# A change to a kernel

A Trainium2 kernel in Tile. Each change is traced through the code before it is run; then its result is given, and at the end why.

## The kernel

This version passes the check below. Parts that the changes do not touch are left out, as marked.

~~~python
from contextlib import ExitStack
import concourse.bass as bass
import concourse.tile as tile
from concourse import mybir
from concourse.bass import ds
from concourse.bass_isa import ReduceOp
from concourse.masks import make_identity
from concourse._compat import with_exitstack
F32 = mybir.dt.float32
F16 = mybir.dt.float16
BF16 = mybir.dt.bfloat16
I32 = mybir.dt.int32
U16 = mybir.dt.uint16
U32 = mybir.dt.uint32
AF = mybir.ActivationFunctionType
ALU = mybir.AluOpType
AX = mybir.AxisListType
PSUM = bass.MemoryType.PSUM
# ... lines 19 to 22 left out
def gnn_ffn_kernel(
    ctx: ExitStack,
    tc: tile.TileContext,
    x: bass.AP,
    src: bass.AP,
    dst: bass.AP,
    gW1: bass.AP,
    ga_src1: bass.AP,
    ga_dst1: bass.AP,
    gb1: bass.AP,
    gW2: bass.AP,
    ga_src2: bass.AP,
    ga_dst2: bass.AP,
    gb2: bass.AP,
    Wqkv: bass.AP,
    Wproj: bass.AP,
    Wrouter: bass.AP,
    W1: bass.AP,
    W2: bass.AP,
    ln1_g: bass.AP,
    ln1_b: bass.AP,
    ln2_g: bass.AP,
    ln2_b: bass.AP,
    out: bass.AP,
):
    nc = tc.nc
    N, D = x.shape
    E = src.shape[0]
    P = 128
    T = 125
    NT = N // T
    DC = D // P
    DH = D // 2
    H, HD = 12, 64
    NE = Wrouter.shape[1]
    FF = W1.shape[2]
    FC = FF // P
    HW = D + 2
    EC = E // T
    EB = 3
    SL = 64
    NP = N // 2
# ... lines 65 to 70 stand in the diff
    NCK = len(BANKS)
    CW = -(-N // NCK)
# ... lines 73 to 82 stand in the diff
    nc.vector.memset(eps, EPS)
    iota8 = const.tile([T, NE], F32, name="iota8")
    nc.gpsimd.iota(iota8, pattern=[[1, NE]], base=0, channel_multiplier=0,
                   allow_small_or_imprecise_dtypes=True)
    def load_big_weight(w, name):
        t = wpool.tile([P, DC, D], F32, tag="w", name=name)
        nc.sync.dma_start(t, w.rearrange("(c p) f -> p c f", p=P))
        return t
    def ln_stats(row):
        st = small.tile([T, 2, 6], F32, tag="st", name="st")
        for s in range(2):
            nc.vector.bn_stats(st[:, s, :], row[:, s * DH:(s + 1) * DH])
        mv = small.tile([T, 2], F32, tag="mv", name="mv")
        nc.vector.bn_aggr(mv, st.rearrange("p a b -> p (a b)"))
        sd = small.tile([T, 1], F32, tag="sd", name="sd")
        nc.scalar.activation(sd, mv[:, 1:2], AF.Sqrt, bias=eps[:T])
        rstd = small.tile([T, 1], F32, tag="rstd", name="rstd")
        nc.vector.reciprocal(rstd, sd)
        return mv[:, 0:1], rstd
    def ln_apply(o, row, mean, rstd):
        nc.vector.tensor_scalar(o, row, mean, rstd, ALU.subtract, ALU.mult)
    def transpose_rows(psum, row, evict):
        for c0 in range(0, DC, 3):
            pt = psum.tile([P, 4, P], F32, tag="tr", name="ptr")
# ... lines 107 to 112 stand in the diff
                tc.tile_pool(name="onehot", bufs=2) as op, \
                tc.tile_pool(name="gwork", bufs=2) as gp, \
                tc.tile_pool(name="epc", bufs=2, space=PSUM) as epc, \
                tc.tile_pool(name="gpt0", bufs=2, space=PSUM) as gpt, \
                tc.tile_pool(name="gpo0", bufs=2, space=PSUM) as gpo:
            ri = ep.tile([T, 2, EC], I32, name="ri")
            nc.sync.dma_start(ri[:, 0, :], dst.rearrange("(p e) -> p e", p=T))
            nc.scalar.dma_start(ri[:, 1, :], src.rearrange("(p e) -> p e", p=T))
            gw = load_big_weight(gW1, "gw1")
            rf = ep.tile([T, 2, EC], F32, name="rf")
            nc.vector.tensor_copy(rf, ri)
            key = ep.tile([T, EC], F32, name="key")
            nc.vector.scalar_tensor_tensor(key, rf[:, 0, :], float(N), rf[:, 1, :], op0=ALU.mult, op1=ALU.add)
            tail = ep.tile([1, SL], F32, name="tail")
            nc.vector.memset(tail, 2.0 * N * N)
            nc.scalar.dma_start(keys[E:E + SL].rearrange("(o e) -> o e", o=1), tail)
            nc.sync.dma_start(keys[0:E].rearrange("(p e) -> p e", p=T), key)
            ones = ep.tile([P, EC], F32, name="ones")
            nc.gpsimd.memset(ones, 1.0)
            node = ep.tile([T, NT], F32, name="node")
            nc.gpsimd.iota(node, pattern=[[T, NT]], base=0, channel_multiplier=1,
                           allow_small_or_imprecise_dtypes=True)
            nc.vector.tensor_scalar(node, node, float(N), None, ALU.mult)
            iota = ep.tile([P, N], F16, name="iota")
            nc.gpsimd.iota(iota, pattern=[[1, N]], base=0, channel_multiplier=0,
                           allow_small_or_imprecise_dtypes=True)
            lane = ep.tile([P, P, PG], BF16, name="lane")
            nc.gpsimd.iota(lane, pattern=[[1, P], [0, PG]], base=0, channel_multiplier=0,
                           allow_small_or_imprecise_dtypes=True)
            upto = ep.tile([P, NT], BF16, name="upto")
            nc.gpsimd.iota(upto, pattern=[[1, NT]], base=1, channel_multiplier=0,
                           allow_small_or_imprecise_dtypes=True)
            ohj = ep.tile([P, NP, 2, NT], BF16, name="ohj")
            nc.gpsimd.memset(ohj, 0.0)
            pf = gpt.tile([P, 4, P], F32, tag="tr", name="pf")
            nc.tensor.transpose(pf[:T, 0, :T], key[:, 0:1].to_broadcast([T, T]), ident[:T, :T])
            heads = ep.tile([T, T], F32, name="heads")
            nc.vector.tensor_copy(heads, pf[:T, 0, :T])
            junk = ep.tile([T, EC], F32, name="junk")
            row = ep.tile([T, NT], F32, name="row")
            for t in range(NT):
                nc.vector.scalar_tensor_tensor(junk[:, :T], heads, node[:, t:t + 1], ones[:T, :T],
                                               op0=ALU.is_lt, op1=ALU.mult, accum_out=row[:, t:t + 1])
            nc.vector.tensor_scalar(row, row, -1.0, 0.0, ALU.add, ALU.max)
            at = ep.tile([T, 2, NT], I32, name="at0")
            nc.vector.tensor_copy(at[:, 0, :], row)
            place = ep.tile([T, NT], F32, name="place")
            for t in range(NT):
                kr = op.tile([T, EC], F32, tag="kr", name="kr", bufs=3)
                nc.gpsimd.indirect_dma_start(
                    out=kr, out_offset=None, in_=keys[0:E].rearrange("(p e) -> p e", p=T),
                    in_offset=bass.IndirectOffsetOnAxis(ap=at[:, 0, t:t + 1], axis=0))
                nc.vector.scalar_tensor_tensor(junk, kr, node[:, t:t + 1], ones[:T, :],
                                               op0=ALU.is_lt, op1=ALU.mult, accum_out=place[:, t:t + 1])
            nc.vector.scalar_tensor_tensor(place, row, float(EC), place, op0=ALU.mult, op1=ALU.add)
            nc.vector.tensor_copy(at[:, 1, :], place)
            win = ep.tile([T, NT, SL], F32, name="win")
            for t in range(NT):
                kw = op.tile([T, SL], F32, tag="kw", name="kw", bufs=3)
                nc.gpsimd.indirect_dma_start(
                    out=kw, out_offset=None, in_=keys.rearrange("(e o) -> e o", o=1),
                    in_offset=bass.IndirectOffsetOnAxis(ap=at[:, 1, t:t + 1], axis=0))
                nc.vector.tensor_scalar(win[:, t, :], kw, node[:, t:t + 1], None, ALU.subtract)
# ... lines 176 to 179 left out
            nc.vector.scalar_tensor_tensor(ge, wf, float(N), ge, op0=ALU.is_lt, op1=ALU.mult,
                                           accum_out=found)
            pf = gpt.tile([P, 4, P], F32, tag="tr", name="psum")
            nc.tensor.matmul(pf[:, 0, 0:1], ones[:T, :P], found, start=True, stop=True)
            good = ep.tile([P, 1], F32, name="good")
            nc.vector.tensor_scalar(good, pf[:, 0, 0:1], float(E), None, ALU.is_equal)
            turns = ep.tile([1, 1], I32, name="turns")
            nc.vector.tensor_scalar(turns, good[0:1], -float(EC // EB), float(EC // EB), ALU.mult, ALU.add)
            lt = ep.tile([P, NP], F32, name="lt")
            for u0 in range(0, NT // 2, 4):
                n = min(4, NT // 2 - u0)
                pt = gpt.tile([P, 4, P], F32, tag="tr", name="pl")
                for u in range(u0, u0 + n):
                    nc.tensor.transpose(pt[:, u - u0, :T], win[:, 2 * u:2 * u + 2, :].rearrange("p t s -> p (t s)"),
                                        ident[:T, :T])
                nc.vector.tensor_copy(lt[:, u0 * T:(u0 + n) * T].rearrange("p (u q) -> p u q", q=T), pt[:, :n, :T])
# ... lines 196 to 207 left out
            for g in range(NP // PG):
                oh = op.tile([P, P, PG], BF16, tag="ohp", name="ohp")
# ... lines 210 to 217 left out
                u, q0 = divmod(g * PG, T)
                o = cnt[:, :, 2 * u * T:2 * (u + 1) * T].rearrange("p j (i q) -> p q i j", i=2)
                nc.scalar.copy(o[:, q0:q0 + PG], pc[:T, :, :, :])
            def evict_to(xT, t, func=None):
                def evict(c0, n, pt):
                    o = xT[:, c0:c0 + n, t * T:(t + 1) * T]
                    if func is not None:
                        nc.scalar.activation(o, pt[:, :n, :T], func)
                    elif c0 == 0:
                        nc.scalar.copy(o, pt[:, :n, :T])
                    else:
                        nc.vector.tensor_copy(o, pt[:, :n, :T])
                return evict
            xT = big.tile([P, DC, N], F32, tag="A", name="xnT")
            for t in range(NT):
                xn = gp.tile([T, D], F32, tag="row", name="xn", bufs=4)
                eng = nc.sync if t % 2 == 0 else nc.scalar
                eng.dma_start(xn, x[t * T:(t + 1) * T, :])
                mean, rstd = ln_stats(xn)
                ln_apply(xn, xn, mean, rstd)
                transpose_rows(gpt, xn, evict_to(xT, t))
            def project(xT, w):
                h = big.tile([T, NT, HW], F32, tag="B", name="h")
                nc.vector.memset(h[:, :, D:D + 1], 1.0)
                for t in range(NT):
                    po = gpo.tile([T, 2, 512], F32, tag="po", name="ph")
# ... lines 244 to 252 left out
            with tc.For_i(0, times, 1) as g:
# ... lines 254 to 260 left out
                for j in range(NT):
                    for c, w in BANKS:
                        pc = gpo.tile([T, 2, 512], F32, tag="po", name="pcs")
# ... lines 264 to 266 left out
                        nc.vector.tensor_tensor(cnt[:, j, c:c + w], cnt[:, j, c:c + w], pc[:, 0, :w], ALU.add)
            for t in range(NT):
                d = cnt[:, t, t * T:(t + 1) * T]
                nc.vector.tensor_tensor(d, d, ident[:T, :T], ALU.add)
        with tc.tile_pool(name="gwork", bufs=2) as gp, \
                tc.tile_pool(name="gvec", bufs=1) as gv, \
                tc.tile_pool(name="gpo", bufs=2, space=PSUM) as gpo, \
                tc.tile_pool(name="gpt", bufs=3, space=PSUM) as gpt:
            def columns_to_rows(cols, o):
                for t0 in range(0, NT, 4):
                    n = min(4, NT - t0)
                    pt = gpt.tile([P, 4, P], F32, tag="tr", name="pes")
                    for t in range(t0, t0 + n):
                        nc.tensor.transpose(pt[:T, t - t0, :T], cols[:, t:t + 1].to_broadcast([T, T]),
                                            ident[:T, :T])
                    nc.vector.tensor_copy(o[:, t0 * T:(t0 + n) * T].rearrange("p (a b) -> p a b", b=T),
                                          pt[:T, :n, :T])
            def gat_layer(layer, h, a_src, a_dst, b):
                vec = gv.tile([T, 3, D], F32, tag="vec", name=f"vec{layer}")
                for i, a in enumerate((a_src, a_dst, b)):
                    nc.scalar.dma_start(vec[:, i, :], bass.AP(tensor=a.tensor, offset=a.offset,
                                                              ap=[[0, T], [1, D]]))
                es = gv.tile([T, 2, NT], F32, tag="es", name=f"es{layer}")
                most = gv.tile([T, N], F32, tag="most", name=f"most{layer}")
                for t in range(NT):
                    for i in range(2):
                        scr = gp.tile([T, D], F32, tag="row", name="scr")
                        nc.vector.scalar_tensor_tensor(scr, h[:, t, :D], 1.0, vec[:, i, :],
                                                       op0=ALU.mult, op1=ALU.mult,
                                                       accum_out=es[:, i, t:t + 1])
                    am = gp.tile([T, N], F32, tag="am", name="am")
                    nc.gpsimd.tensor_scalar(am, cnt[:, t, :], 0.0, -BIG, ALU.is_equal, ALU.mult)
                    if t == 0:
                        nc.vector.tensor_scalar(most, am, es[:, 0, t:t + 1], None, ALU.add)
                    else:
                        nc.vector.scalar_tensor_tensor(most, am, es[:, 0, t:t + 1], most,
                                                       op0=ALU.add, op1=ALU.max)
                mx = gv.tile([T, NT], F32, tag="mx", name="mx")
                for t0 in range(0, NT, 4):
                    n = min(4, NT - t0)
                    pt = gpt.tile([P, 4, P], F32, tag="tr", name="pmx")
                    for t in range(t0, t0 + n):
                        nc.tensor.transpose(pt[:T, t - t0, :T], most[:, t * T:(t + 1) * T], ident[:T, :T])
                    nc.vector.tensor_reduce(mx[:, t0:t0 + n], pt[:T, :n, :T], AX.X, ALU.max)
                ed = es[:, 1, :]
                nc.vector.tensor_add(mx, mx, ed)
                nc.vector.scalar_tensor_tensor(mx, mx, SLOPE, mx, op0=ALU.mult, op1=ALU.max)
                cd = gv.tile([T, 3, NT], F32, tag="cd", name="cd")
                nc.vector.tensor_sub(cd[:, 0, :], ed, mx)
                nc.vector.scalar_tensor_tensor(cd[:, 1, :], ed, SLOPE, mx, op0=ALU.mult, op1=ALU.subtract)
                nc.vector.tensor_scalar(cd[:, 2, :], es[:, 0, :], SLOPE, None, ALU.mult)
                rows = gv.tile([T, 2, N], F32, tag="rows", name="rows")
                for i in range(2):
                    columns_to_rows(cd[:, i, :], rows[:, i, :])
                for d0, nd in PARTS:
                    cs = slice(d0 * T, (d0 + nd) * T)
                    ws = []
                    for j in range(NT):
                        e = gp.tile([T, 2, PW], F32, tag="e", name="e")
                        nc.scalar.activation(e[:, 0, :nd * T], rows[:, 0, cs], AF.Exp, bias=es[:, 0, j:j + 1])
                        nc.scalar.activation(e[:, 1, :nd * T], rows[:, 1, cs], AF.Exp, bias=cd[:, 2, j:j + 1])
                        nc.vector.scalar_tensor_tensor(e[:, 0, :nd * T], e[:, 0, :nd * T], 1.0, e[:, 1, :nd * T],
                                                       op0=ALU.min, op1=ALU.max)
                        wt = gp.tile([T, PW], F32, tag="wt", name="wt", bufs=14)
                        nc.vector.scalar_tensor_tensor(wt[:, :nd * T], e[:, 0, :nd * T], 1.0, cnt[:, j, cs],
                                                       op0=ALU.min, op1=ALU.mult)
                        ws.append(wt)
                    for d in range(d0, d0 + nd):
                        po = gpo.tile([T, 2, 512], F32, tag="po", name="pagg")
                        for s in range(2):
                            for j in range(NT):
                                nc.tensor.matmul(po[:, s, :DH + s], ws[j][:, (d - d0) * T:(d - d0 + 1) * T],
                                                 h[:, j, s * DH:(s + 1) * DH + s],
                                                 start=(j == 0), stop=(j == NT - 1))
                        rz = small.tile([T, 1], F32, tag="rz", name="rz")
                        nc.vector.reciprocal(rz, po[:, 1, DH:DH + 1])
                        o = gp.tile([T, D], F32, tag="row", name="o")
                        nc.vector.scalar_tensor_tensor(
                            o.rearrange("p (s d) -> p s d", s=2), po[:, :, :DH], rz,
                            vec[:, 2, :].rearrange("p (s d) -> p s d", s=2), op0=ALU.mult, op1=ALU.add)
                        yield d, o
            x1T = None
            for t, o in gat_layer(1, h, ga_src1, ga_dst1, gb1):
                if t == 0:
                    x1T = big.tile([P, DC, N], F32, tag="A", name="x1T")
# ... lines 352 to 534 stand in the diff
        'L0_ffn_ln1_b', 'L0_ffn_ln2_g', 'L0_ffn_ln2_b']
_OUTS = [((1250, 768), 'float32')]
def kernel(**inputs):
    import numpy as _np
    import concourse.bacc as _bacc
    import concourse.tile as _tile
    from concourse import mybir as _mybir
    from concourse.bass_utils import run_bass_kernel_spmd as _run
    nc = _bacc.Bacc("TRN2", target_bir_lowering=False, num_devices=1)
    arrays, args = {}, []
    for name in _INS:
        a = _np.ascontiguousarray(inputs[name])
        arrays[f"in_{name}_dram"] = a
        args.append(nc.dram_tensor(f"in_{name}_dram", a.shape, _mybir.dt.from_np(a.dtype), kind="ExternalInput").ap())
    for i, (shape, dtype) in enumerate(_OUTS):
        dt = _mybir.dt.from_np(_np.dtype(dtype))
        args.append(nc.dram_tensor(f"out_{i}_dram", shape, dt, kind="ExternalOutput").ap())
    with _tile.TileContext(nc) as tc:
        gnn_ffn_kernel(tc, *args)
# ... lines 554 to 556 left out
~~~

## The check

Each version is built for the chip and then run in the instruction-level simulator with its race detector on. The run must end, and the outputs must be finite and agree with the reference within bounds. A version can fail by a data race, a semaphore race, a deadlock, NaN or inf, wrong values, a read of memory that it has not written, or a refusal by the build. The simulator fills memory that was never written with NaN and refuses most reads of bytes that still belong to an earlier tile. Tile gives a tile its slot at its first write; tiles of one tag take their slots in the order in which the code first writes them, while other ready work may be reordered; a deadlock over slots is found when the kernel is built.

## Change 1, to the kernel above

~~~diff
--- before.py
+++ after.py
@@ -65,6 +65,10 @@
     PG = 25
     PARTS = [(0, 4), (4, 3), (7, 3)]
     PW = 4 * T
+    CAP = 512
+    REG = 10 * P
+    NOWHERE = NE * REG
+    assert REG >= N and CAP % P == 0
     assert EC * T == E and EC % EB == 0 and 2 * SL == P and T % PG == 0 and NT % 2 == 0
     assert NT * T == N and DC * P == D and FC * P == FF and DH <= 512
     BANKS = [(c, min(512, N - c)) for c in range(0, N, 512)]
@@ -73,10 +77,15 @@
     CHUNKS = [(c, min(CW, N - c)) for c in range(0, N, CW)]
     const = ctx.enter_context(tc.tile_pool(name="const", bufs=1))
     big = ctx.enter_context(tc.tile_pool(name="big", bufs=1))
-    wpool = ctx.enter_context(tc.tile_pool(name="w", bufs=1))
     small = ctx.enter_context(tc.tile_pool(name="small", bufs=3))
     dram = ctx.enter_context(tc.tile_pool(name="dram", bufs=1, space=bass.MemoryType.DRAM))
     keys = dram.tile([E + SL], F32, name="keys")
+    xsd = dram.tile([N, D], F32, name="xsd")
+    xd = dram.tile([NE * REG, D], F32, name="xd")
+    od = dram.tile([NE * REG, D], F32, name="od")
+    gate = ctx.enter_context(tc.tile_pool(name="gate", bufs=1))
+    late = ctx.enter_context(ExitStack())
+    wpool = late.enter_context(tc.tile_pool(name="w", bufs=1))
     ident = const.tile([P, P], F32, name="ident")
     make_identity(nc, ident)
     eps = const.tile([P, 1], F32, name="eps")
@@ -107,6 +116,18 @@
             for c in range(c0, c0 + 3):
                 nc.tensor.transpose(pt[:, c - c0, :T], row[:, c * P:(c + 1) * P], ident[:T, :T])
             evict(c0, 3, pt)
+    def affine(xT, t, i):
+        def evict(c0, n, pt):
+            for c in range(c0, c0 + n):
+                nc.scalar.activation(xT[:, c, t * T:(t + 1) * T], pt[:, c - c0, :T], AF.Identity,
+                                     scale=lnp[:, i, c:c + 1], bias=lnp[:, i + 1, c:c + 1])
+        return evict
+    def split_rows(eng, o, i):
+        eng.dma_start(o[0:112], i[0:112])
+        eng.dma_start(o[112:T], i[112:T])
+    lnp = const.tile([P, 4, DC], F32, name="lnp")
+    wr = const.tile([P, DC, NE], F32, name="wr")
+    st0 = const.tile([T, 2, NT], F32, name="st0")
     with tc.tile_pool(name="cnt", bufs=1) as cpool:
         cnt = cpool.tile([T, NT, N], U16, name="cnt")
         with tc.tile_pool(name="edge", bufs=1) as ep, \
@@ -352,183 +373,378 @@
                     gw = load_big_weight(gW2, "gw2")
                 transpose_rows(gpt, o, evict_to(x1T, t, AF.Relu))
             h = project(x1T, gw)
-            xs = big.tile([T, NT, D], F32, tag="A", name="xs")
-            for t in range(NT):
-                eng = nc.sync if t % 2 == 0 else nc.scalar
-                eng.dma_start(xs[:, t, :], x[t * T:(t + 1) * T, :])
+            for i, a in enumerate((ln1_g, ln1_b, ln2_g, ln2_b)):
+                nc.scalar.dma_start(lnp[:, i, :], a.rearrange("(c p) -> p c", p=P))
+            nc.scalar.dma_start(wr, Wrouter.rearrange("(c p) e -> p c e", p=P))
             for t, o in gat_layer(2, h, ga_src2, ga_dst2, gb2):
-                nc.vector.tensor_add(xs[:, t, :], xs[:, t, :], o)
-    big2 = ctx.enter_context(tc.tile_pool(name="big2", bufs=1))
-    lnp = const.tile([P, 4, DC], F32, name="lnp")
-    for i, a in enumerate((ln1_g, ln1_b, ln2_g, ln2_b)):
-        nc.scalar.dma_start(lnp[:, i, :], a.rearrange("(c p) -> p c", p=P))
-    wr = const.tile([P, DC, NE], F32, name="wr")
-    nc.scalar.dma_start(wr, Wrouter.rearrange("(c p) e -> p c e", p=P))
-    st0 = const.tile([T, 2, NT], F32, name="st0")
+                if t == 0:
+                    yT = big.tile([P, DC, N], F32, tag="A", name="yT")
+                    wv = wpool.tile([P, DC, D], F32, tag="w", name="wv")
+                    nc.sync.dma_start(wv, Wqkv[:, 2 * D:3 * D].rearrange("(c p) f -> p c f", p=P))
+                xr = gp.tile([T, D], F32, tag="xr", name="xres")
+                nc.sync.dma_start(xr, x[t * T:(t + 1) * T, :])
+                nc.vector.tensor_add(xr, xr, o)
+                nc.scalar.dma_start(xsd[t * T:(t + 1) * T, :], xr)
+                mean, rstd = ln_stats(xr)
+                nc.vector.tensor_copy(st0[:, 0, t:t + 1], mean)
+                nc.vector.tensor_copy(st0[:, 1, t:t + 1], rstd)
+                y = gp.tile([T, D], F32, tag="row", name="y")
+                ln_apply(y, xr, mean, rstd)
+                mean, rstd = ln_stats(y)
+                ln_apply(y, y, mean, rstd)
+                transpose_rows(gpt, y, affine(yT, t, 0))
+    attn = late.enter_context(tc.tile_pool(name="attn", bufs=1))
+    aT = attn.tile([P, DC, N], F32, name="aT")
     with tc.tile_pool(name="att", bufs=2) as ap, \
-            tc.tile_pool(name="att1", bufs=1) as ap1, \
             tc.tile_pool(name="aps", bufs=2, space=PSUM) as aps, \
-            tc.tile_pool(name="apt", bufs=2, space=PSUM) as apt:
-        def affine(xT, t, i):
-            def evict(c0, n, pt):
-                for c in range(c0, c0 + n):
-                    nc.scalar.activation(xT[:, c, t * T:(t + 1) * T], pt[:, c - c0, :T], AF.Identity,
-                                         scale=lnp[:, i, c:c + 1], bias=lnp[:, i + 1, c:c + 1])
-            return evict
-        wv = wpool.tile([P, DC, D], F32, tag="w", name="wv")
-        nc.sync.dma_start(wv, Wqkv[:, 2 * D:3 * D].rearrange("(c p) f -> p c f", p=P))
-        yT = big2.tile([P, DC, N], F32, tag="Y", name="yT")
-        for t in range(NT):
-            mean, rstd = ln_stats(xs[:, t, :])
-            nc.vector.tensor_copy(st0[:, 0, t:t + 1], mean)
-            nc.vector.tensor_copy(st0[:, 1, t:t + 1], rstd)
-            y = ap.tile([T, D], F32, tag="row", name="y")
-            ln_apply(y, xs[:, t, :], mean, rstd)
-            mean, rstd = ln_stats(y)
-            ln_apply(y, y, mean, rstd)
-            transpose_rows(apt, y, affine(yT, t, 0))
+            tc.tile_pool(name="apm", bufs=1, space=PSUM) as apm, \
+            tc.tile_pool(name="apa", bufs=1, space=PSUM) as apa:
+        heads = [slice(i * HD, (i + 1) * HD) for i in range(2)]
+        BW = 105
+        NB = 4
+        NS = 9
+        def pair_psum(name):
+            return aps.tile([P, 2, 512], F32, tag="s", name=name)
+        zero = ap.tile([P, D], F32, name="zero", bufs=1)
+        nc.gpsimd.memset(zero, 0.0)
+        for e in range(NE):
+            nc.gpsimd.dma_start(xd[e * REG:(e + 1) * REG, :].rearrange("(p r) d -> p r d", p=P),
+                                zero[:, None, :].to_broadcast([P, REG // P, D]))
         v = big.tile([T, NT, D], F32, tag="B", name="v")
         for t in range(NT):
+            pv = pair_psum("pv")
             for s in range(2):
-                pv = apt.tile([P, 512], F32, tag="tr", name="pv")
                 for c in range(DC):
-                    nc.tensor.matmul(pv[:T, :DH], yT[:, c, t * T:(t + 1) * T],
+                    nc.tensor.matmul(pv[:T, s, :DH], yT[:, c, t * T:(t + 1) * T],
                                      wv[:, c, s * DH:(s + 1) * DH],
                                      start=(c == 0), stop=(c == DC - 1))
-                if s == 0:
-                    nc.scalar.copy(v[:, t, s * DH:(s + 1) * DH], pv[:T, :DH])
-                else:
-                    nc.vector.tensor_copy(v[:, t, s * DH:(s + 1) * DH], pv[:T, :DH])
+            nc.scalar.copy(v[:, t, :].rearrange("p (s d) -> p s d", s=2), pv[:T, :, :DH])
         wp = load_big_weight(Wproj, "wp")
-        aT = ap1.tile([P, DC, N], F32, name="aT")
-        QG = 2
-        for p in range(DC):
-            wqk = ap.tile([P, DC, 2, P], F32, tag="wqk", name="wqk")
+        onesf = ap.tile([T, HD], F32, name="onesf", bufs=1)
+        nc.vector.memset(onesf, 1.0)
+        def queries_keys(p):
+            wqk = ap.tile([P, DC, 2, P], F32, tag="wqk", name="wqk", bufs=1)
             for i in range(2):
                 nc.sync.dma_start(wqk[:, :, i, :], Wqkv[:, i * D + p * P:i * D + (p + 1) * P].rearrange(
                     "(c p) f -> p c f", p=P))
             qk = ap.tile([P, 2, N], F32, tag="qk", name="qk")
-            for i in range(2):
-                for c0, w in CHUNKS:
-                    pq = apt.tile([P, 512], F32, tag="tr", name="pq")
+            yield qk
+            for c0, w in CHUNKS:
+                pq = pair_psum("pq")
+                for i in range(2):
                     for c in range(DC):
-                        nc.tensor.matmul(pq[:, :w], wqk[:, c, i, :], yT[:, c, c0:c0 + w],
+                        nc.tensor.matmul(pq[:, i, :w], wqk[:, c, i, :], yT[:, c, c0:c0 + w],
                                          start=(c == 0), stop=(c == DC - 1))
-                    if i == 0:
-                        nc.scalar.mul(qk[:, i, c0:c0 + w], pq[:, :w], HD ** -0.5)
-                    else:
-                        nc.vector.tensor_copy(qk[:, i, c0:c0 + w], pq[:, :w])
-            for q0 in range(0, NT, QG):
-                pTs = []
-                for hh in range(2):
-                    r = hh * HD
-                    pT = ap.tile([T, NT, QG * T], F32, tag="pT", name="pT")
-                    pTs.append(pT)
-                    for qi in range(QG):
-                        q = q0 + qi
-                        ps = aps.tile([T, NCK * 512], F32, tag="ps", name="ps")
-                        for c0, w in BANKS:
-                            nc.tensor.matmul(ps[:, c0:c0 + w], qk[r:r + HD, 0, q * T:(q + 1) * T],
-                                             qk[r:r + HD, 1, c0:c0 + w], start=True, stop=True)
-                        nm = small.tile([T, 1], F32, tag="nm", name="anm")
-                        nc.vector.tensor_reduce(nm, ps[:, :N], AX.X, ALU.max, negate=True)
-                        e = ap.tile([T, N], F32, tag="e", name="ae")
-                        z = small.tile([T, 1], F32, tag="z", name="az")
-                        nc.scalar.activation(e, ps[:, :N], AF.Exp, bias=nm, accum_out=z)
-                        rz = small.tile([T, 1], F32, tag="rz", name="arz")
-                        nc.vector.reciprocal(rz, z)
-                        nc.vector.tensor_scalar(e, e, rz, None, ALU.mult)
-                        for j0 in range(0, NT, 4):
-                            n = min(4, NT - j0)
-                            pt = apt.tile([P, 4, P], F32, tag="tr", name="pp")
-                            for j in range(j0, j0 + n):
-                                nc.tensor.transpose(pt[:T, j - j0, :T], e[:, j * T:(j + 1) * T],
-                                                    ident[:T, :T])
-                            o = pT[:, j0:j0 + n, qi * T:(qi + 1) * T]
-                            if j0 == 4:
-                                nc.vector.tensor_copy(o, pt[:T, :n, :T])
-                            else:
-                                nc.scalar.copy(o, pt[:T, :n, :T])
-                pav = apt.tile([P, 512], F32, tag="tr", name="pav")
-                for hh in range(2):
-                    hd0 = (2 * p + hh) * HD
-                    for j in range(NT):
-                        nc.tensor.matmul(pav[hh * HD:(hh + 1) * HD, :QG * T], v[:, j, hd0:hd0 + HD],
-                                         pTs[hh][:, j, :], start=(j == 0), stop=(j == NT - 1))
-                nc.vector.tensor_copy(aT[:, p, q0 * T:(q0 + QG) * T], pav[:, :QG * T])
-        y2 = big2.tile([T, NT, D], F32, tag="Y", name="y2")
-        fT = big.tile([P, DC, N], F32, tag="B", name="fT")
-        top = const.tile([T, NT, 8], F32, name="top")
-        at = const.tile([T, NT, 8], U32, name="at")
+                    if i == 1:
+                        nc.scalar.mul(qk[:, 0, c0:c0 + w], pq[:, 0, :w], HD ** -0.5)
+                        nc.vector.tensor_copy(qk[:, 1, c0:c0 + w], pq[:, 1, :w])
+                    yield None
+        class Unit:
+            def __init__(self, p, k, qk):
+                self.p, self.qk = p, qk
+                self.c0, self.w = CHUNKS[k]
+                self.starts = [min(b * BW, self.w - BW) for b in range(NB)]
+                self.s = []
+            def scores(self, j):
+                w = self.w
+                st = pair_psum("st")
+                for i, r in enumerate(heads):
+                    nc.tensor.matmul(st[:T, i, :w], self.qk[r, 1, j * T:(j + 1) * T],
+                                     self.qk[r, 0, self.c0:self.c0 + w], start=True, stop=True)
+                s = ap.tile([T, 2, CW], F32, tag="sT", name="sT", bufs=14)
+                nc.scalar.copy(s[:, :, :w], st[:T, :, :w])
+                self.s.append(s)
+                if j == 1:
+                    self.most = ap.tile([T, 2, CW], F32, tag="most", name="most")
+                if j > 0:
+                    prev = self.s[0] if j == 1 else self.most
+                    nc.vector.tensor_tensor(self.most[:, :, :w], prev[:, :, :w], st[:T, :, :w], ALU.max)
+            def top(self):
+                pt = pair_psum("ptop").rearrange("p i (b k) -> p i b k", b=NB)
+                for i in range(2):
+                    for b, q in enumerate(self.starts):
+                        nc.tensor.transpose(pt[:BW, i, b, :T], self.most[:, i, q:q + BW], ident[:T, :T])
+                self.m = small.tile([BW, 2, NB], F32, tag="m", name="m")
+                nc.vector.tensor_reduce(self.m, pt[:BW, :, :, :T], AX.X, ALU.max)
+            def row(self):
+                self.mb = apm.tile([P, 2, 512], F32, tag="mb", name="mb")
+                for i in range(2):
+                    for b, q in enumerate(self.starts):
+                        nc.tensor.transpose(self.mb[:T, i, q:q + BW], self.m[:, i, b:b + 1].to_broadcast([BW, T]),
+                                            ident[:BW, :BW])
+            def weights(self, j):
+                w, s = self.w, self.s[j]
+                nc.vector.tensor_tensor(s[:, :, :w], s[:, :, :w], self.mb[:T, :, :w], ALU.subtract)
+                nc.scalar.activation(s[:, :, :w], s[:, :, :w], AF.Exp)
+                if j == 1:
+                    self.acc = ap.tile([T, 2, CW], F32, tag="acc", name="acc")
+                if 0 < j < NS:
+                    prev = self.s[0] if j == 1 else self.acc
+                    nc.gpsimd.tensor_tensor(self.acc[:, :, :w], prev[:, :, :w], s[:, :, :w], ALU.add)
+            def values(self, j):
+                w, s = self.w, self.s[j]
+                if j == 0:
+                    self.pav = apa.tile([P, 512], F32, tag="pav", name="pav")
+                    self.pz = apa.tile([P, 512], F32, tag="pz", name="pz")
+                for i, r in enumerate(heads):
+                    hd0 = (2 * self.p + i) * HD
+                    nc.tensor.matmul(self.pav[r, :w], v[:, j, hd0:hd0 + HD], s[:, i, :w],
+                                     start=(j == 0), stop=(j == NT - 1))
+                if j >= NS:
+                    self.sums(s, j == NS, False)
+                if j == NT - 1:
+                    self.sums(self.acc, False, True)
+            def sums(self, t, start, stop):
+                for i, r in enumerate(heads):
+                    nc.tensor.matmul(self.pz[r, :self.w], onesf, t[:, i, :self.w], start=start, stop=stop)
+            def divide(self):
+                rz = ap.tile([P, CW], F32, tag="rz", name="rz", bufs=1)
+                nc.vector.reciprocal(rz[:, :self.w], self.pz[:, :self.w])
+                nc.vector.tensor_tensor(aT[:, self.p, self.c0:self.c0 + self.w], self.pav[:, :self.w],
+                                        rz[:, :self.w], ALU.mult)
+        def go(steps):
+            if steps is not None:
+                next(steps, None)
+        steps = queries_keys(0)
+        qks = [next(steps)]
+        for _ in steps:
+            pass
+        units = [(p, k) for p in range(DC) for k in range(NCK)]
+        u = Unit(0, 0, qks[0])
+        for j in range(NT):
+            u.scores(j)
+        steps = None
+        for n, (p, k) in enumerate(units):
+            if k == 0:
+                steps = None
+                if p + 1 < DC:
+                    steps = queries_keys(p + 1)
+                    qks.append(next(steps))
+            u.top()
+            go(steps)
+            u.row()
+            u.weights(0)
+            go(steps)
+            nxt = Unit(*units[n + 1], qks[units[n + 1][0]]) if n + 1 < len(units) else None
+            for j in range(NT):
+                if nxt is not None:
+                    nxt.scores(j)
+                if j + 1 < NT:
+                    u.weights(j + 1)
+                u.values(j)
+            u.divide()
+            u = nxt
+    top = gate.tile([T, NT, 8], F32, name="top")
+    atf = gate.tile([T, 2, NT], F32, name="atf")
+    rank = gate.tile([T, 2, NT], F32, name="rank")
+    slot = gate.tile([P, NT, 2], I32, name="slot")
+    more = gate.tile([1, 1], I32, name="more")
+    ones = gate.tile([T, T], F32, name="ones")
+    before = gate.tile([T, T], F32, name="before")
+    nc.vector.memset(ones, 1.0)
+    nc.gpsimd.memset(slot, NOWHERE)
+    nc.gpsimd.iota(before, pattern=[[1, T]], base=0, channel_multiplier=-1,
+                   allow_small_or_imprecise_dtypes=True)
+    nc.vector.tensor_scalar(before, before, 0.0, None, ALU.is_gt)
+    xs = big.tile([T, NT, D], F32, tag="A", name="xs")
+    first_w = big.tile([P, 2 * DC * FF], F32, tag="B", name="first_w")
+    def load_expert(w, w1s, w2s):
+        w1 = w[:, :DC * FF].rearrange("p (c f) -> p c f", c=DC)
+        w2 = w[:, DC * FF:].rearrange("p (c f) -> p c f", c=FC)
+        nc.sync.dma_start(w1, w1s)
+        nc.sync.dma_start(w2, w2s)
+        return w1, w2
+    def expert(e):
+        return W1[e].rearrange("(c p) f -> p c f", p=P), W2[e].rearrange("(c p) f -> p c f", p=P)
+    with tc.tile_pool(name="proj", bufs=3, reuse_waits="tile") as pp, \
+            tc.tile_pool(name="ppo", bufs=2, space=PSUM) as ppo, \
+            tc.tile_pool(name="ppt", bufs=2, space=PSUM) as ppt, \
+            tc.tile_pool(name="ppl", bufs=2, space=PSUM) as ppl:
         for t in range(NT):
-            ln_apply(y2[:, t, :], xs[:, t, :], st0[:, 0, t:t + 1], st0[:, 1, t:t + 1])
+            split_rows(nc.sync if t % 2 == 0 else nc.scalar, xs[:, t, :], xsd[t * T:(t + 1) * T, :])
+        w = load_expert(first_w, *expert(0))
+        def product(t):
+            po = ppo.tile([T, 2, 512], F32, tag="po", name="po")
             for s in range(2):
-                po = apt.tile([P, 512], F32, tag="tr", name="po")
                 for c in range(DC):
-                    nc.tensor.matmul(po[:T, :DH], aT[:, c, t * T:(t + 1) * T],
+                    nc.tensor.matmul(po[:, s, :DH], aT[:, c, t * T:(t + 1) * T],
                                      wp[:, c, s * DH:(s + 1) * DH],
                                      start=(c == 0), stop=(c == DC - 1))
-                o = y2[:, t, s * DH:(s + 1) * DH]
-                nc.vector.tensor_add(o, o, po[:T, :DH])
-            mean, rstd = ln_stats(y2[:, t, :])
-            yn = ap.tile([T, D], F32, tag="row", name="yn")
-            ln_apply(yn, y2[:, t, :], mean, rstd)
-            transpose_rows(apt, yn, affine(fT, t, 2))
-            pl = apt.tile([P, 512], F32, tag="tr", name="pl")
+            y2 = pp.tile([T, D], F32, tag="y2", name="y2")
+            ln_apply(y2, xs[:, t, :], st0[:, 0, t:t + 1], st0[:, 1, t:t + 1])
+            o = y2.rearrange("p (s d) -> p s d", s=2)
+            nc.vector.tensor_tensor(o, o, po[:, :, :DH], ALU.add)
+            mean, rstd = ln_stats(y2)
+            yn = pp.tile([P, D], F32, tag="yn", name="yn")
+            if t < 3:
+                nc.gpsimd.memset(yn[96:P], 0.0)
+            ln_apply(yn[:T], y2, mean, rstd)
+            nc.vector.tensor_add(xs[:, t, :], xs[:, t, :], y2)
+            return yn
+        seen = None
+        def route(t, yn, seen):
+            fT = pp.tile([P, DC, T], F32, tag="fT", name="fT", bufs=2)
+            transpose_rows(ppt, yn[:T], affine(fT, 0, 2))
+            pl = ppl.tile([P, 512], F32, tag="pl", name="pl")
             for c in range(DC):
-                nc.tensor.matmul(pl[:T, :NE], fT[:, c, t * T:(t + 1) * T], wr[:, c, :],
+                nc.tensor.matmul(pl[:T, :NE], fT[:, c, :], wr[:, c, :],
                                  start=(c == 0), stop=(c == DC - 1))
             lg = small.tile([T, NE], F32, tag="lg", name="lg")
             nc.vector.tensor_copy(lg, pl[:T, :NE])
             nc.vector.max(top[:, t, :], lg)
-            nc.vector.max_index(at[:, t, :], top[:, t, :], lg)
-    with tc.tile_pool(name="moe", bufs=2) as mp, \
-            tc.tile_pool(name="gate", bufs=1) as gate, \
-            tc.tile_pool(name="mph", bufs=4, space=PSUM) as mph, \
+            at = small.tile([T, 8], U32, tag="at", name="at")
+            nc.vector.max_index(at, top[:, t, :], lg)
+            nc.vector.tensor_copy(atf[:, :, t], at[:, 0:2])
+            oh = small.tile([T, 2, NE], F32, tag="oh", name="oh")
+            for i in range(2):
+                nc.vector.tensor_scalar(oh[:, i, :], iota8, atf[:, i, t:t + 1], None, ALU.is_equal)
+            both = small.tile([T, NE], F32, tag="both", name="both")
+            nc.vector.tensor_add(both, oh[:, 0, :], oh[:, 1, :])
+            pr = ppl.tile([P, 512], F32, tag="pl", name="prk")
+            nc.tensor.matmul(pr[:T, :NE], before, both, start=True, stop=(t == 0))
+            if t > 0:
+                nc.tensor.matmul(pr[:T, :NE], ones, seen, start=False, stop=True)
+            new = small.tile([T, NE], F32, tag="seen", name="seen")
+            if t == 0:
+                nc.vector.tensor_copy(new, both)
+            else:
+                nc.vector.tensor_add(new, seen, both)
+            for i in range(2):
+                nc.vector.scalar_tensor_tensor(oh[:, i, :], oh[:, i, :], 1.0, pr[:T, :NE],
+                                               op0=ALU.mult, op1=ALU.mult, accum_out=rank[:, i, t:t + 1])
+            nc.vector.scalar_tensor_tensor(slot[:T, t, :], atf[:, :, t], float(REG), rank[:, :, t],
+                                           op0=ALU.mult, op1=ALU.add)
+            for i in range(2):
+                nc.gpsimd.indirect_dma_start(
+                    out=xd, out_offset=bass.IndirectOffsetOnAxis(ap=slot[:, t, i:i + 1], axis=0),
+                    in_=yn, in_offset=None, bounds_check=NE * REG - 1, oob_is_err=False)
+            return new
+        yns = [product(0)]
+        for t in range(NT):
+            if t + 1 < NT:
+                yns.append(product(t + 1))
+            seen = route(t, yns[t], seen)
+        pn = ppl.tile([P, 512], F32, tag="pl", name="pn")
+        nc.tensor.matmul(pn[:T, :NE], ones, seen, start=True, stop=True)
+        most = small.tile([T, 1], F32, tag="mostn", name="mostn")
+        nc.vector.tensor_reduce(most, pn[:T, :NE], AX.X, ALU.max)
+        nc.vector.tensor_scalar(most, most, float(CAP), float(NE), ALU.is_gt, ALU.mult)
+        nc.vector.tensor_copy(more, most[0:1])
+    late.close()
+    NS = CAP // P
+    with tc.tile_pool(name="moe", bufs=2, reuse_waits="tile") as mp, \
+            tc.tile_pool(name="gates", bufs=1, reuse_waits="tile") as gt, \
+            tc.tile_pool(name="mpt", bufs=2, space=PSUM) as mpt, \
+            tc.tile_pool(name="mph", bufs=2, space=PSUM) as mph, \
             tc.tile_pool(name="mpo", bufs=2, space=PSUM) as mpo:
-        we = gate.tile([T, NT, NE], F32, name="we")
-        pr = gate.tile([T, 2, NT], F32, name="pr")
-        atf = gate.tile([T, 2, NT], F32, name="atf")
-        for i in range(2):
-            nc.vector.tensor_copy(atf[:, i, :], at[:, :, i])
+        def fetch(rows, n):
+            xr = []
+            for s in range(n):
+                r = mp.tile([P, D], F32, tag="xr", name="xr", bufs=6)
+                nc.sync.dma_start(r, rows[s * P:(s + 1) * P, :])
+                xr.append(r)
+            return xr
+        def turn(xr):
+            n = len(xr)
+            xT = mp.tile([P, DC, CAP], F32, tag="xT", name="xT")
+            for c in range(DC):
+                pt = mpt.tile([P, 512], F32, tag="pt", name="pt")
+                for s in range(n):
+                    nc.tensor.transpose(pt[:, s * P:(s + 1) * P], xr[s][:, c * P:(c + 1) * P], ident)
+                if c % 2 == 0:
+                    nc.scalar.activation(xT[:, c, :n * P], pt[:, :n * P], AF.Identity,
+                                         scale=lnp[:, 2, c:c + 1], bias=lnp[:, 3, c:c + 1])
+                else:
+                    nc.vector.tensor_scalar(xT[:, c, :n * P], pt[:, :n * P], lnp[:, 2, c:c + 1],
+                                            lnp[:, 3, c:c + 1], ALU.mult, ALU.add)
+            return xT
+        def first(w1, xT, n):
+            hT = mp.tile([P, FC, CAP], F32, tag="hT", name="hT")
+            for f in range(FC):
+                ph = mph.tile([P, 512], F32, tag="ph", name="phe")
+                for c in range(DC):
+                    nc.tensor.matmul(ph[:, :n * P], w1[:, c, f * P:(f + 1) * P], xT[:, c, :n * P],
+                                     start=(c == 0), stop=(c == DC - 1))
+                nc.scalar.activation(hT[:, f, :n * P], ph[:, :n * P], AF.Gelu)
+            return hT
+        def second(w2, hT, n, rows):
+            for s in range(n):
+                po = mpo.tile([P, 2, 512], F32, tag="po", name="poe")
+                for d in range(2):
+                    for f in range(FC):
+                        nc.tensor.matmul(po[:, d, :DH], hT[:, f, s * P:(s + 1) * P],
+                                         w2[:, f, d * DH:(d + 1) * DH],
+                                         start=(f == 0), stop=(f == FC - 1))
+                ot = mp.tile([P, D], F32, tag="ot", name="ot", bufs=4)
+                nc.scalar.copy(ot.rearrange("p (s d) -> p s d", s=2), po[:, :, :DH])
+                nc.scalar.dma_start(rows[s * P:(s + 1) * P, :], ot)
+        backs = [gt.tile([P, D], F32, name=f"back{t}") for t in range(NT)]
+        def collect(t, index, weight):
+            nc.gpsimd.indirect_dma_start(
+                out=backs[t], out_offset=None, in_=od,
+                in_offset=bass.IndirectOffsetOnAxis(ap=index, axis=0),
+                bounds_check=NE * REG - 1, oob_is_err=False)
+            nc.vector.scalar_tensor_tensor(xs[:, t, :], backs[t][:T], weight, xs[:, t, :],
+                                           op0=ALU.mult, op1=ALU.add)
+        xr = fetch(xd[0:CAP, :], NS)
+        for t in range(NT):
+            nc.gpsimd.memset(backs[t], 0.0)
+        pr = gt.tile([T, 2, NT], F32, name="pr")
         nc.vector.tensor_sub(pr[:, 1, :], top[:, :, 1], top[:, :, 0])
         nc.scalar.activation(pr[:, 1, :], pr[:, 1, :], AF.Exp)
         nc.vector.tensor_scalar_add(pr[:, 0, :], pr[:, 1, :], 1.0)
         nc.vector.reciprocal(pr[:, 0, :], pr[:, 0, :])
         nc.vector.tensor_mul(pr[:, 1, :], pr[:, 1, :], pr[:, 0, :])
-        oh = gate.tile([T, 2, NT, NE], F32, name="oh")
-        for i in range(2):
-            nc.vector.tensor_tensor(oh[:, i], iota8[:, None, :].to_broadcast([T, NT, NE]),
-                                    atf[:, i, :, None].to_broadcast([T, NT, NE]), ALU.is_equal)
-            nc.vector.tensor_tensor(oh[:, i], oh[:, i],
-                                    pr[:, i, :, None].to_broadcast([T, NT, NE]), ALU.mult)
-        nc.vector.tensor_add(we, oh[:, 0], oh[:, 1])
+        fits = gt.tile([T, 2, NT], F32, name="fits")
+        nc.vector.tensor_scalar(fits, rank, float(CAP), None, ALU.is_lt)
+        here = gt.tile([T, 2, NT], F32, name="here")
+        part = gt.tile([T, 2, NT], F32, name="part")
+        place = gt.tile([T, 2, NT], F32, name="place")
+        nc.vector.scalar_tensor_tensor(place, atf, float(REG), rank, op0=ALU.mult, op1=ALU.add)
+        nc.vector.tensor_scalar(place, place, -float(NOWHERE), None, ALU.add)
+        def find(e, inside, index, weight):
+            nc.vector.tensor_scalar(here, atf, e, None, ALU.is_equal)
+            nc.vector.tensor_tensor(part, here, fits, ALU.mult)
+            if not inside:
+                nc.vector.tensor_sub(part, here, part)
+            nc.vector.tensor_tensor(here, part, place, ALU.mult)
+            nc.vector.scalar_tensor_tensor(index, here[:, 0, :], float(NOWHERE), here[:, 1, :],
+                                           op0=ALU.add, op1=ALU.add)
+            nc.vector.tensor_tensor(part, part, pr, ALU.mult)
+            nc.vector.tensor_add(weight, part[:, 0, :], part[:, 1, :])
+        index = gt.tile([P, NE + 1, NT], I32, name="index")
+        weight = gt.tile([T, NE + 1, NT], F32, name="weight")
+        nc.gpsimd.memset(index, NOWHERE)
+        turn_no = gt.tile([T, 1], F32, name="turn_no")
+        nc.vector.memset(turn_no, 0.0)
+        over = nc.values_load(more[0:1, 0:1], min_val=0, max_val=NE)
+        with tc.For_i(0, over, 1) as e:
+            w1, w2 = load_expert(mp.tile([P, 2 * DC * FF], F32, tag="w", name="wo"),
+                                 W1[ds(e, 1)].rearrange("o (c p) f -> p (o c) f", p=P),
+                                 W2[ds(e, 1)].rearrange("o (c p) f -> p (o c) f", p=P))
+            for r0 in range(CAP, REG, P):
+                xo = mp.tile([P, D], F32, tag="xr", name="xo", bufs=6)
+                nc.sync.dma_start(xo, xd[ds(e * REG + r0, P), :])
+                hT = first(w1, turn([xo]), 1)
+                second(w2, hT, 1, od[ds(e * REG + r0, P), :])
+            find(turn_no, False, index[:T, NE, :], weight[:, NE, :])
+            for t in range(NT):
+                collect(t, index[:, NE, t:t + 1], weight[:, NE, t:t + 1])
+            nc.vector.tensor_scalar(turn_no, turn_no, 1.0, None, ALU.add)
+        xT = turn(xr)
         for e in range(NE):
-            w1 = mp.tile([P, DC, FF], F32, tag="w1", name="w1")
-            nc.sync.dma_start(w1, W1[e].rearrange("(c p) f -> p c f", p=P))
-            w2 = mp.tile([P, FC, D], F32, tag="w2", name="w2")
-            nc.sync.dma_start(w2, W2[e].rearrange("(c p) f -> p c f", p=P))
-            hT = mp.tile([P, FC, N], F32, tag="hT", name="hT")
-            for f in range(FC):
-                for c0, w in CHUNKS:
-                    ph = mph.tile([P, 512], F32, tag="ph", name="phe")
-                    for c in range(DC):
-                        nc.tensor.matmul(ph[:, :w], w1[:, c, f * P:(f + 1) * P], fT[:, c, c0:c0 + w],
-                                         start=(c == 0), stop=(c == DC - 1))
-                    nc.scalar.activation(hT[:, f, c0:c0 + w], ph[:, :w], AF.Gelu)
+            w1, w2 = w
+            hT = first(w1, xT, NS)
+            find(float(e), True, index[:T, e, :], weight[:, e, :])
+            if e + 1 < NE:
+                w = load_expert(mp.tile([P, 2 * DC * FF], F32, tag="w", name="we"), *expert(e + 1))
+                xr = fetch(xd[(e + 1) * REG:(e + 1) * REG + CAP, :], NS)
+                xT = turn(xr)
+            second(w2, hT, NS, od[e * REG:e * REG + CAP, :])
             for t in range(NT):
-                po = mpo.tile([T, 2, 512], F32, tag="po", name="poe")
-                for s in range(2):
-                    for f in range(FC):
-                        nc.tensor.matmul(po[:, s, :DH], hT[:, f, t * T:(t + 1) * T],
-                                         w2[:, f, s * DH:(s + 1) * DH],
-                                         start=(f == 0), stop=(f == FC - 1))
-                acc = y2[:, t, :].rearrange("p (s d) -> p s d", s=2)
-                nc.vector.scalar_tensor_tensor(acc, po[:, :, :DH], we[:, t, e:e + 1], acc,
-                                               op0=ALU.mult, op1=ALU.add)
+                collect(t, index[:, e, t:t + 1], weight[:, e, t:t + 1])
                 if e == NE - 1:
-                    nc.vector.tensor_add(y2[:, t, :], y2[:, t, :], xs[:, t, :])
-                    nc.sync.dma_start(out[t * T:(t + 1) * T, :], y2[:, t, :])
+                    split_rows(nc.sync if t % 2 == 0 else nc.scalar, out[t * T:(t + 1) * T, :], xs[:, t, :])
 _INS = ['x', 'src', 'dst', 'L0_gnn_W1', 'L0_gnn_att_src1', 'L0_gnn_att_dst1', 'L0_gnn_b1',
         'L0_gnn_W2', 'L0_gnn_att_src2', 'L0_gnn_att_dst2', 'L0_gnn_b2', 'L0_ffn_Wqkv',
         'L0_ffn_Wproj', 'L0_ffn_Wrouter', 'L0_ffn_W1', 'L0_ffn_W2', 'L0_ffn_ln1_g',
~~~

### Trace

1. Hunks in order.
- Hunk 1 adds `CAP` = 512, `REG` = 1280, `NOWHERE` = NE·1280.
- Hunk 2 adds DRAM tiles `xsd`, `xd`, `od` and pool `gate`; `wpool` moves under the stack `late`.
- Hunk 3 moves `affine` up, adds `split_rows`, declares `lnp`, `wr`, `st0` early.
- Hunk 4: GAT layer 2 writes `yT` (tag A), `wv` (tag w), `xsd`; attention is rewritten with tags s, mb, pav, pz, sT, most, acc; routing scatters `yn` to `xd`; experts run on gathered rows through `od`, with a `For_i` for overflow.

2. Tags A and w in layer 2. Is the earlier tile finished? `x1T` and `gw2` are last read in `h = project(x1T, gw)`, before `yT` and `wv` are first written. `wp` follows the `pv` matmuls, the last readers of `wv`. `v` (B) follows the last read of `h`. `xs` (A) and `first_w` (B) follow the last readers of `yT` and `v` in attention. No cycle forms. `lnp` is loaded before the first `affine`.

3. Tag `row` in `gwork`, 2 slots. For d: `o` takes one slot and `y` the other. `o` is freed by `tensor_add(xr, xr, o)`, `y` by its transposes. The next `o` needs only the first. Closed.

4. Pool order. `late` holds `w` and `attn`; `gate` opens before `late`; `att` and `proj` close before `late.close()`. Pools close in stack order.

5. PSUM banks. Attention: `aps` 2×2, `apm` 2, `apa` pav+pz 2, total 8. Projection: 4+2+2 = 8. MoE: 2+2+4 = 8. Each meets the limit exactly.

6. SBUF in attention, per partition, with N = 1250, CW = 417. big: A max(30000, 30720) = 30720, B 10·770·4 = 30800. w 18432; aT 30000; zero 3072; wqk 6144; qk 20000; sT 14×3336 = 46704; most 6672; acc 6672; rz 1668; onesf 256; const, gate and small about 4000. Sum about 205,100 bytes against about 212,992, so 7 KiB spare. FF is not printed, so B's growth from `first_w` (48·FF bytes) and the MoE total cannot be formed. The `load_expert` views need FC·D = DC·FF, which always holds. Layer 2 adds `xr` 6144 and drops nothing there.

7. Does sT deadlock with 14 slots? Unit u holds 10 tiles. `u.s[0]` is read by `values(0)` and by the `acc` add in `weights(1)`, both written in trip j = 0. Tile `s[j]` is freed after trip j. At `nxt.scores(j)` live tiles are (10−j)+j+1 = 11. On the PE, `nxt.scores(j)` from j = 3 on needs a slot of tag s, freed by the ScalarE copy and VectorE max of two trips earlier. Demand stays under 14.

8. Is `most` right, given that `weights` changes `s` in place? `scores(1)` reads `s[0]` before any `weights(0)` of that unit. Covered width: w = 417 gives starts 0, 105, 210, 312, ending at 417; w = 416 gives 311+105 = 416. `ptop` views 512 as 4×128 and only `[:BW, :, :, :T]` is written and read. In `row`, overlapping blocks write the same maximum twice, and all of `mb[:T, :, :w]` is written. Each VectorE op has a single PSUM input.

9. `mb` has one slot. The next `row()` follows `weights(9)` of u, written in trip 8. `pav` and `pz` are released by `divide()` before the next `values(0)`. `qks[p+1]`: `go` runs twice per unit, and the generator has 6 `yield None`. Units k = 0, 1, 2 give six steps, the last before `nxt = Unit(p+1, 0)`. The sixth step writes the last chunk ahead of its yield, so `qk` is complete when first read. The two `qk` slots alternate, and p−1 was last read in the scores of (p−1, 2).

10. Accumulation groups. `pav[r]` uses partitions 0–63 and 64–127 of one bank. The Trainium skill, PSUM — Partial Sum Buffer, states that a start flag clears bits only on the quadrants written, so the heads are independent. `pz`: with NS = 9, `acc` = s0+…+s8; at j = 9 `sums(s, True, False)` then `sums(acc, False, True)`. All ten key tiles are summed. The later `NS = CAP // P` rebinds only after attention is traced.

11. Row tiles in `scores`. Head 0 reads partitions 0–63 and head 1 reads 64–127, so these are two row tiles. The same PSUM page warns that different row tiles must not write one bank together. `st[:T, i, :w]` puts head i in bank i of the pair, and another live `s` tile has other banks. When a slot is reused it waits for its readers. No collision follows.

12. `yn` padding: is it a read of another tile's bytes? `yn` is `[P, D]` with 3 slots. `ln_apply(yn[:T], …)` writes partitions 0–124. `memset(yn[96:P], 0.0)` runs only `if t < 3`. The scatter reads `in_=yn`, all 128 partitions. For t = 0, 1, 2 every byte is written under that tile. For t = 3 the tile is new, takes the slot of `yn` 0, and nothing writes partitions 125–127 under the new tile. Those bytes still belong to tile t = 0.

13. Does the bounds check keep them from being read? `slot` rows 125–127 keep `NOWHERE` from the memset, above `bounds_check=NE * REG - 1`, with `oob_is_err=False`, so those rows are not written to `xd`. The source operand still names 128 partitions. The Trainium skill does not say whether a skipped row's source is read. The pool is opened with `reuse_waits="tile"`, whose meaning is not printed; it names waits, and no line gives the new tile ownership of the bytes. On the printed lines, `route(3, …)` names unwritten partitions of its tile as a source.

14. Ranks. `before[p, j]` = 1 for j > p, so `before.T @ both` counts earlier tokens in the tile and `ones @ seen` adds earlier tiles. Indices are unique, and rank < 1250 ≤ 1280. `xd` is zeroed whole first, so fetched padding rows are finite.

15. Gathers. `backs` are zeroed once and are the same tiles throughout. A skipped row keeps finite data times weight 0. `find`: index = NOWHERE + place, or NOWHERE when no match. Inside rows lie below CAP and are written by `second`. Overflow rows 512–1279 are written in the loop before `collect`. `od` is named whole as a source while partly unwritten, a lesser risk of the same class.

16. Residual. `xs += y2`, then the weighted expert outputs are added, equal to the old y2 + moe + xs. The six `xr` slots hold 4 tiles across the loop, leaving 2 for `xo`.

17. Weighing. Slots, banks, groups and values close. A space refusal is possible through the unknown FF but not shown. The open finding is the scatter at t = 3, reading `yn[125:128]`, which belongs to an earlier tile on every schedule. The forecast is a refused read there, with a pass if skipped rows are not counted as read.

Verdict before the run: it reads memory that it has not written, or goes out of bounds (chance of passing: 42 in 100).

### Result

The version deadlocked.

~~~text
DeadlockException: Deadlock detected!
Tile xo_7234 (needed by I-7219, BassTileLoopBlock from kernel.py::721) is waiting for a slot of tag 'xr' of pool 'moe' (bufs=6); only 4 of that tag's slots are held (by xr_7169, xr_7171, xr_7173, xr_7175), but this control-flow block can't start until as many are free as its body uses.
If the tiles on a line above must be live at the same time, raise bufs= for their tag or give some of them another tag.
  line 768, in kernel: with _tile.TileContext(nc) as tc:
~~~

## Trying a fix

The message says that loop block I-7219 cannot start: tag `xr` of pool `moe` has 6 slots, and xr_7169, xr_7171, xr_7173 and xr_7175 hold 4. Those are the `CAP // P` = 4 tiles of `xr = fetch(xd[0:CAP, :], NS)`, which is written before `tc.For_i`, while their only reader, `xT = turn(xr)`, follows it. The body writes (1280 − 512) / 128 = 6 `xo` tiles under that tag and wants 6 free slots; 2 remain. Change 1 set the fetch too early. The repair must keep no `xr` tile live across the loop; moving the fetch below it costs no SBUF, unlike another tag or more slots. No other rotating tag of `moe` is held there. Separately, step 12's finding is mended by zeroing the padding of every `yn`.

~~~diff
--- before.py
+++ after.py
@@ -577,6 +577,5 @@
             mean, rstd = ln_stats(y2)
             yn = pp.tile([P, D], F32, tag="yn", name="yn")
-            if t < 3:
-                nc.gpsimd.memset(yn[96:P], 0.0)
+            nc.gpsimd.memset(yn[96:P], 0.0)
             ln_apply(yn[:T], y2, mean, rstd)
             nc.vector.tensor_add(xs[:, t, :], xs[:, t, :], y2)
@@ -687,5 +686,4 @@
             nc.vector.scalar_tensor_tensor(xs[:, t, :], backs[t][:T], weight, xs[:, t, :],
                                            op0=ALU.mult, op1=ALU.add)
-        xr = fetch(xd[0:CAP, :], NS)
         for t in range(NT):
             nc.gpsimd.memset(backs[t], 0.0)
@@ -732,4 +730,5 @@
                 collect(t, index[:, NE, t:t + 1], weight[:, NE, t:t + 1])
             nc.vector.tensor_scalar(turn_no, turn_no, 1.0, None, ALU.add)
+        xr = fetch(xd[0:CAP, :], NS)
         xT = turn(xr)
         for e in range(NE):
~~~

All 6 slots are free when the loop starts, and 4 are taken only after it, so the wait closes with no added tile or byte. The unconditional memset precedes `ln_apply` on the same tile, so rows 96 to 124 are overwritten and 125 to 127 stay zero. The deadlock may have hidden a later fault: the gather names the partly unwritten `od` as its source, and the loop uses dynamic slices. These outweigh the risk of the patch itself. Chance of passing: 77 in 100.

The patched version passed the check.

The run confirms that the loop is placed once no `xr` tile is held; the patched version was not run on a chip. The patch cures the fault for the check and gives up fetching expert 0's rows before the loop. "The repair must keep no `xr` tile live across the loop" is false, and so is the claim that another tag must cost SBUF: by the message's rule, a tag of its own with 2 slots for `xo`, with `xr` cut to 4 slots, would keep the fetch in equal space. No run tried this. No run tested the `yn` hunk alone.

## Why change 1 failed

The deciding rule comes from the message: a control-flow block starts only when as many slots of a tag are free as its body uses. Its start does not wait for them one at a time, as straight-line code does. Here the holders are released only by code after the block, whose `pt` and `xT` tiles follow the body's in the order of their tags, so neither side can go first. Before the change this part had no `For_i` and no tag with tiles live across one; its experts ran in a plain Python loop.

On a chip. The build stops while the instructions are being ordered, so no program exists and nothing reaches a chip.

The trace in hindsight. Step 16 reached the place and closed it wrongly: "The six `xr` slots hold 4 tiles across the loop, leaving 2 for `xo`." It never counted the body's tiles against the 2 free slots, nor asked what frees the other 4. That called for an open question.

Step 17's "Slots, banks, groups and values close" is therefore false. A slot deadlock is found at build, so it also comes before any read in the simulator.

The suspected read in steps 12 and 13, `yn[125:128]` from t = 3, is neither confirmed nor refuted. The build of the failing version stopped first, and the patched version writes those rows for every t. As a forecast of this result it was wrong. The patched version's pass shows that the bank counts of step 5 and the `sT` slots of step 7 fit, and that the space left open in step 6 suffices.

To carry over. When a change allocates tiles inside a control-flow block, such as a `tc.For_i` body, under a tag that also has tiles written before the block and used again only after it, compare the slots that the body's allocations of that tag can use, which cannot exceed `bufs`, with the slots left free at entry. By the message, the block does not start until as many slots are free as its body uses.
